# Main convolution loop: evacuation of the direct bands split between VectorE and ScalarE, one read semaphore per bank group, and VectorE's trip reordered

A Trainium2 kernel in raw Bass, reviewed for correctness before it was run.

## The reference

~~~python
import numpy as np
import jax
import jax.numpy as jnp
def _softmax(x, axis=-1):
    return jax.nn.softmax(x, axis=axis)
def _gelu(x):
    return jax.nn.gelu(x, approximate=True)
def _silu(x):
    return jax.nn.silu(x)
def _sigmoid(x):
    return jax.nn.sigmoid(x)
def _layernorm(x, axis=-1, eps=1e-5):
    m = jnp.mean(x, axis=axis, keepdims=True)
    v = jnp.var(x, axis=axis, keepdims=True)
    return (x - m) / jnp.sqrt(v + eps)
def _scatter_add(tgt, idx, src, axis=0):
    return tgt.at[idx].add(src)
def _segment_sum(src, seg, n):
    return jax.ops.segment_sum(src, seg, n)
kernel_name = 'mk_conv_preact_d1_conv_nchw64_f793cb'
def setup_inputs(seed: int = 0):
    np.random.seed(seed)
    _w = jnp.asarray
    def _rec_inputs():
        import jax
        import jax.numpy as jnp
        _gk = jax.random.key(seed)
        x = -0.0002091 + 1 * jax.random.normal(jax.random.fold_in(_gk, 1), (8, 64, 224, 224), jnp.float32)
        return x
    x = _rec_inputs()
    def _L0_conv_setup():
        import jax, jax.numpy as jnp
        import numpy as np
        B, C, H, W = (8, 64, 224, 224)
        C3 = 3 * C
        DEC_LO = [-0.07576571478927333, -0.02963552764599851, 0.49761866763201545, 0.8037387518059161, 0.29785779560527736, -0.09921954357684722, -0.012603967262037833, 0.0322231006040427]
        DEC_HI = [-0.0322231006040427, -0.012603967262037833, 0.09921954357684722, 0.29785779560527736, -0.8037387518059161, 0.49761866763201545, 0.02963552764599851, -0.07576571478927333]
        _MX = [0, 0, 6, 0, 0, 1, 1, 4, 5, 1, 3, 0, 0, 0, 3, 2]
        _MY = [0, 1, 0, 5, 2, 0, 2, 0, 0, 6, 0, 4, 6, 3, 5, 2]
        _S = H // 7
        def _dct_filter(h, w, mapper_x, mapper_y, channel):
            cp = channel // len(mapper_x)
            def basis(u, n):
                b = np.cos(np.pi * u * (np.arange(n) + 0.5) / n) / np.sqrt(n)
                return b * np.sqrt(2.0) if u != 0 else b
            filt = np.zeros((channel, h, w), np.float32)
            for i, (u, v) in enumerate(zip(mapper_x, mapper_y)):
                filt[i * cp:(i + 1) * cp] = np.outer(basis(u, h), basis(v, w))
            return jnp.asarray(filt)
        DCT_LOW = _dct_filter(H, W, [u * _S for u in _MX], [v * _S for v in _MY], C)
        DCT_HIGH = _dct_filter(H, W, [u * _S for u in _MX], [v * _S for v in _MY], C3)
        def _circ(x, filt, dil, axis):
            return sum((fk * jnp.roll(x, -k * dil, axis=axis) for k, fk in enumerate(filt)))
        def _swt2_level3(a):
            for dil in (1, 2):
                a = _circ(_circ(a, DEC_LO, dil, 1), DEC_LO, dil, 2)
            d = 4
            aL = _circ(a, DEC_LO, d, 1)
            aH = _circ(a, DEC_HI, d, 1)
            cA = _circ(aL, DEC_LO, d, 2)
            cH = _circ(aL, DEC_HI, d, 2)
            cV = _circ(aH, DEC_LO, d, 2)
            cD = _circ(aH, DEC_HI, d, 2)
            return (cA, cH, cV, cD)
        def conv3x3(x, w, b):
            y = jax.lax.conv_general_dilated(x, w, (1, 1), ((1, 1), (1, 1)), dimension_numbers=('NCHW', 'OIHW', 'NCHW'))
            return y + b[None, :, None, None]
        def conv1x1(x, w, b):
            return jnp.einsum('oc,nchw->nohw', w, x) + b[None, :, None, None]
        def _attention(x, dctw, Wd, bd, Wa, ba, W1, W2):
            y = jnp.sum(conv1x1(x, Wd, bd) * dctw[None], axis=(2, 3))
            scale = jax.nn.sigmoid(jax.nn.relu(y @ W1.T) @ W2.T)
            return conv1x1(x, Wa, ba) * scale[:, :, None, None]
        key = jax.random.key(seed)
        ks = jax.random.split(key, 17)
        def nrm(k, shape, scale=1.0):
            return (jax.random.normal(k, shape) * scale).astype(jnp.float32)
        return {'x': nrm(ks[0], (B, C, H, W)), 'W_id': nrm(ks[1], (C, C, 3, 3), 1 / np.sqrt(C * 9)), 'b_id': nrm(ks[2], (C,), 0.01), 'W_dl': nrm(ks[3], (C, C), 1 / np.sqrt(C)), 'b_dl': nrm(ks[4], (C,), 0.01), 'W_al': nrm(ks[5], (C, C), 1 / np.sqrt(C)), 'b_al': nrm(ks[6], (C,), 0.01), 'W1_low': nrm(ks[7], (C // 16, C), 1 / np.sqrt(C)), 'W2_low': nrm(ks[8], (C, C // 16), 1 / np.sqrt(C // 16)), 'W_dh': nrm(ks[9], (C3, C3), 1 / np.sqrt(C3)), 'b_dh': nrm(ks[10], (C3,), 0.01), 'W_ah': nrm(ks[11], (C3, C3), 1 / np.sqrt(C3)), 'b_ah': nrm(ks[12], (C3,), 0.01), 'W1_high': nrm(ks[13], (C3 // 16, C3), 1 / np.sqrt(C3)), 'W2_high': nrm(ks[14], (C3, C3 // 16), 1 / np.sqrt(C3 // 16)), 'W_enc': nrm(ks[15], (C, 4 * C, 3, 3), 1 / np.sqrt(4 * C * 9)), 'b_enc': nrm(ks[16], (C,), 0.01)}
    _L0_conv_all = _L0_conv_setup()
    _L0_conv_in = {k: v for k, v in _L0_conv_all.items() if k in ('W_id', 'b_id', 'W_dl', 'b_dl', 'W_al', 'b_al', 'W1_low', 'W2_low', 'W_dh', 'b_dh', 'W_ah', 'b_ah', 'W1_high', 'W2_high', 'W_enc', 'b_enc', )}
    del _L0_conv_all
    return {
        "x": x,
        "L0_conv_W_id": _L0_conv_in["W_id"],
        "L0_conv_b_id": _L0_conv_in["b_id"],
        "L0_conv_W_dl": _L0_conv_in["W_dl"],
        "L0_conv_b_dl": _L0_conv_in["b_dl"],
        "L0_conv_W_al": _L0_conv_in["W_al"],
        "L0_conv_b_al": _L0_conv_in["b_al"],
        "L0_conv_W1_low": _L0_conv_in["W1_low"],
        "L0_conv_W2_low": _L0_conv_in["W2_low"],
        "L0_conv_W_dh": _L0_conv_in["W_dh"],
        "L0_conv_b_dh": _L0_conv_in["b_dh"],
        "L0_conv_W_ah": _L0_conv_in["W_ah"],
        "L0_conv_b_ah": _L0_conv_in["b_ah"],
        "L0_conv_W1_high": _L0_conv_in["W1_high"],
        "L0_conv_W2_high": _L0_conv_in["W2_high"],
        "L0_conv_W_enc": _L0_conv_in["W_enc"],
        "L0_conv_b_enc": _L0_conv_in["b_enc"],
    }
def reference(x, L0_conv_W_id, L0_conv_b_id, L0_conv_W_dl, L0_conv_b_dl, L0_conv_W_al, L0_conv_b_al, L0_conv_W1_low, L0_conv_W2_low, L0_conv_W_dh, L0_conv_b_dh, L0_conv_W_ah, L0_conv_b_ah, L0_conv_W1_high, L0_conv_W2_high, L0_conv_W_enc, L0_conv_b_enc):
    import jax
    import jax.numpy as jnp
    def _L0_conv_ref(x, W_id, b_id, W_dl, b_dl, W_al, b_al, W1_low, W2_low, W_dh, b_dh, W_ah, b_ah, W1_high, W2_high, W_enc, b_enc):
        import jax, jax.numpy as jnp
        import numpy as np
        B, C, H, W = (8, 64, 224, 224)
        C3 = 3 * C
        DEC_LO = [-0.07576571478927333, -0.02963552764599851, 0.49761866763201545, 0.8037387518059161, 0.29785779560527736, -0.09921954357684722, -0.012603967262037833, 0.0322231006040427]
        DEC_HI = [-0.0322231006040427, -0.012603967262037833, 0.09921954357684722, 0.29785779560527736, -0.8037387518059161, 0.49761866763201545, 0.02963552764599851, -0.07576571478927333]
        _MX = [0, 0, 6, 0, 0, 1, 1, 4, 5, 1, 3, 0, 0, 0, 3, 2]
        _MY = [0, 1, 0, 5, 2, 0, 2, 0, 0, 6, 0, 4, 6, 3, 5, 2]
        _S = H // 7
        def _dct_filter(h, w, mapper_x, mapper_y, channel):
            cp = channel // len(mapper_x)
            def basis(u, n):
                b = np.cos(np.pi * u * (np.arange(n) + 0.5) / n) / np.sqrt(n)
                return b * np.sqrt(2.0) if u != 0 else b
            filt = np.zeros((channel, h, w), np.float32)
            for i, (u, v) in enumerate(zip(mapper_x, mapper_y)):
                filt[i * cp:(i + 1) * cp] = np.outer(basis(u, h), basis(v, w))
            return jnp.asarray(filt)
        DCT_LOW = _dct_filter(H, W, [u * _S for u in _MX], [v * _S for v in _MY], C)
        DCT_HIGH = _dct_filter(H, W, [u * _S for u in _MX], [v * _S for v in _MY], C3)
        def _circ(x, filt, dil, axis):
            return sum((fk * jnp.roll(x, -k * dil, axis=axis) for k, fk in enumerate(filt)))
        def _swt2_level3(a):
            for dil in (1, 2):
                a = _circ(_circ(a, DEC_LO, dil, 1), DEC_LO, dil, 2)
            d = 4
            aL = _circ(a, DEC_LO, d, 1)
            aH = _circ(a, DEC_HI, d, 1)
            cA = _circ(aL, DEC_LO, d, 2)
            cH = _circ(aL, DEC_HI, d, 2)
            cV = _circ(aH, DEC_LO, d, 2)
            cD = _circ(aH, DEC_HI, d, 2)
            return (cA, cH, cV, cD)
        def conv3x3(x, w, b):
            y = jax.lax.conv_general_dilated(x, w, (1, 1), ((1, 1), (1, 1)), dimension_numbers=('NCHW', 'OIHW', 'NCHW'))
            return y + b[None, :, None, None]
        def conv1x1(x, w, b):
            return jnp.einsum('oc,nchw->nohw', w, x) + b[None, :, None, None]
        def _attention(x, dctw, Wd, bd, Wa, ba, W1, W2):
            y = jnp.sum(conv1x1(x, Wd, bd) * dctw[None], axis=(2, 3))
            scale = jax.nn.sigmoid(jax.nn.relu(y @ W1.T) @ W2.T)
            return conv1x1(x, Wa, ba) * scale[:, :, None, None]
        res = conv3x3(x, W_id, b_id)
        cA, cH, cV, cD = _swt2_level3(x[0])
        cA_t = cA[None]
        high = jnp.stack([cH, cV, cD], axis=1).reshape(1, C3, H, W)
        low_att = _attention(cA_t, DCT_LOW, W_dl, b_dl, W_al, b_al, W1_low, W2_low)
        high_att = _attention(high, DCT_HIGH, W_dh, b_dh, W_ah, b_ah, W1_high, W2_high)
        dmt = jnp.concatenate([low_att, high_att], axis=1)
        out = jax.nn.leaky_relu(conv3x3(dmt, W_enc, b_enc), 0.01)
        return out + res
    def _gn(v, G=32, eps=1e-5):
        B_, C_, H_, W_ = v.shape
        g = v.reshape(B_, G, C_ // G, H_, W_)
        m = jnp.mean(g, axis=(2, 3, 4), keepdims=True)
        s = jnp.var(g, axis=(2, 3, 4), keepdims=True)
        return ((g - m) / jnp.sqrt(s + eps)).reshape(v.shape)
    def _ln_c(v, eps=1e-6):
        m = jnp.mean(v, axis=1, keepdims=True)
        s = jnp.var(v, axis=1, keepdims=True)
        return (v - m) / jnp.sqrt(s + eps)
    def _ln_t(v, eps=1e-5):
        m = jnp.mean(v, axis=-1, keepdims=True)
        s = jnp.var(v, axis=-1, keepdims=True)
        return (v - m) / jnp.sqrt(s + eps)
    def _to_tokens(v):
        B_, C_, H_, W_ = v.shape
        return v.reshape(B_, C_, H_ * W_).transpose(0, 2, 1)
    def _from_tokens(t, like):
        B_, C_, H_, W_ = like.shape
        return t.transpose(0, 2, 1).reshape(B_, C_, H_, W_)
    x = x + _L0_conv_ref(_gn(x), L0_conv_W_id, L0_conv_b_id, L0_conv_W_dl, L0_conv_b_dl, L0_conv_W_al, L0_conv_b_al, L0_conv_W1_low, L0_conv_W2_low, L0_conv_W_dh, L0_conv_b_dh, L0_conv_W_ah, L0_conv_b_ah, L0_conv_W1_high, L0_conv_W2_high, L0_conv_W_enc, L0_conv_b_enc)
    return x
_drawn_inputs = setup_inputs
def setup_inputs(seed=0):
    import zlib
    import numpy as np
    out = dict(_drawn_inputs(seed))
    spreads = {}
    factors = {'L0_conv_b_id': 8.0,
     'L0_conv_b_dl': 5.556,
     'L0_conv_b_al': 29.269,
     'L0_conv_b_ah': 27.209,
     'L0_conv_b_enc': 8.0}
    for name, (base, spread) in spreads.items():
        noise = np.random.default_rng([zlib.crc32(name.encode()), seed]).standard_normal(out[name].shape)
        drawn = base * np.exp(spread * noise) if base else spread * noise
        out[name] = jnp.asarray(drawn.astype(out[name].dtype))
    for name, factor in factors.items():
        out[name] = (out[name] * factor).astype(out[name].dtype)
    return out
~~~

## The kernel before

This version passed the check below.

Parts that the change does not touch are left out, as marked.

~~~python
from collections import namedtuple
from contextlib import ExitStack
import numpy as np
import concourse.bass as bass
from concourse import mybir
ALU = mybir.AluOpType
ACT = mybir.ActivationFunctionType
AX = mybir.AxisListType
F32 = mybir.dt.float32
F16 = mybir.dt.float16
B, C, H, W = 8, 64, 224, 224
HW = H * W
G = 32
P = 128
HALF = H // 2
EPS = 1e-5
TAPS = 9
WP = W + 2
R = 8
NB = HALF // R
RH = R + 2
NT = 2 * W
XS = 3
NREC = HALF // 2
MINIMAL = (2, 4, 6, 8, 10, 12, 13)
DIRECT = tuple(b for b in range(NB) if b not in MINIMAL)
NSET = 6
VR = 2 * R
LB = B - 1
CR = 8
NCH = HALF // CR
PER = CR // 2
ER = 8
NE = H // ER
EH = ER + 2
CH = 4
NTILE = W // 4
NI = 6
NODES = [0.0, 0.75, -0.75, 1.5, -1.5]
STEP = 0.75
VW = NI * NTILE
MN = CH * NTILE
EN = ER * W // 2
D_EVEN_AT = 6952
SMALL_AT = 14136
KEPT = HALF - 7 * (1 + 2 + 4)
CG = 8
NGR = C // CG
HR = HALF
GS = 2 * CG * HALF
SX = CR * W
ROWS = HR * P
DEC_LO = [-0.07576571478927333, -0.02963552764599851, 0.49761866763201545, 0.8037387518059161,
          0.29785779560527736, -0.09921954357684722, -0.012603967262037833, 0.0322231006040427]
DEC_HI = [-0.0322231006040427, -0.012603967262037833, 0.09921954357684722, 0.29785779560527736,
          -0.8037387518059161, 0.49761866763201545, 0.02963552764599851, -0.07576571478927333]
MX = [0, 0, 6, 0, 0, 1, 1, 4, 5, 1, 3, 0, 0, 0, 3, 2]
MY = [0, 1, 0, 5, 2, 0, 2, 0, 0, 6, 0, 4, 6, 3, 5, 2]
NK = len(MX)
NF = 7
SUM_L = float(np.sum(DEC_LO) ** 3)
SUM_H = float(np.sum(DEC_LO) ** 2 * np.sum(DEC_HI))
NG = 2 * NF
NS1 = 2 * H + NG
SUBBAND = [1, 2, 3]
# ... lines 66 to 68 left out
def input_transform():
# ... lines 70 to 72 left out
    wanted = np.array([[float(j == m + k) for j in range(NI)] for m in range(4) for k in range(3)])
    b = np.linalg.lstsq(system, wanted, rcond=None)[0]
    b[np.abs(b) < 1e-12] = 0.0
    b[5] /= STEP ** 3
    return b
def constants():
# ... lines 79 to 94 left out
    for t in range(NTILE):
        for j in range(NI):
            if 0 <= 4 * t - 1 + j < W:
                fw[:, 0, :, t] += low[4 * t - 1 + j][:, None] * bt[:, j]
                fw[:, 1, :, t] += high[4 * t - 1 + j][:, None] * bt[:, j]
    fw = fw.reshape(H, 2 * VW)
    fw_hi = fw.astype(np.float16)
# ... lines 102 to 136 left out
def conv_preact(nc, t, out):
    x = t["x"]
    scratch = nc.dram_tensor("row_filtered", (2, HALF, H, P), F32, kind="Internal").ap()
    with ExitStack() as top:
        def sb(stack, name, shape, dt=F32):
            return stack.enter_context(nc.sbuf_tensor(name, shape, dt))
        def sem(stack, name):
            return stack.enter_context(nc.semaphore(name))
        ps = top.enter_context(nc.psum_tensor("ps", [P, 8, 512], F32))
# ... lines 146 to 266 left out
def before_maps(nc, x, t, scratch, psum, sb, sem, rows, rows_out, step_in, xg, pool_of, spot, u_sum, mv, names, c3, partner, fw, halo, s_in,
# ... lines 268 to 270 left out
    with ExitStack() as s1:
# ... lines 272 to 348 left out
        CUT = (0, 6 * C, 9 * C)
        LAST = 3
# ... lines 351 to 361 left out
        FIRST = 24
# ... lines 363 to 366 left out
        def sync(sp):
# ... lines 368 to 391 left out
            for n in names:
                sp.dma_start(c3[n][(slice(None),) * len(t[n].shape)], t[n]).then_inc(consts_in, 16)
            for k in range(NGR, 2 * NGR):
                g = k - NGR
# ... lines 396 to 422 left out
            sp.wait_ge(rows_out[0], 32)
            for lane in (0, 32):
                sp.dma_start(b32[lane:lane + 6, :], brow.rearrange("a k y i e -> a (k y) (i e)")).then_inc(b32_in, 16)
            for u in range(2):
                sp.wait_ge(first_split, 2 + u)
# ... lines 428 to 545 left out
        def scalar(act):
            def excite():
# ... lines 548 to 550 left out
                act.wait_ge(sig_done, 2)
                act.activation(was_low, c3["wa_low"][:, :], ACT.Identity, scale=sg[0:C, 0:1]).then_inc(was_ready, 1)
                act.activation(bs[0:C, 0:1], c3["ba"][0:C, 0:1], ACT.Identity, scale=sg[0:C, 0:1]).then_inc(was_ready, 1)
                for g in range(2):
                    act.activation(was_high[:, g, :], c3["wa_high"][:, g, :], ACT.Identity, scale=sg[:, 1 + g:2 + g])\
                       .then_inc(was_ready, 1)
                    act.activation(bs[:, 1 + g:2 + g], c3["ba"][:, 1 + g:2 + g], ACT.Identity, scale=sg[:, 1 + g:2 + g])\
                       .then_inc(was_ready, 1)
            def bias():
# ... lines 560 to 600 left out
        def vector(dve):
# ... lines 602 to 622 left out
            def mean():
                dve.wait_ge(mean_done, 1)
                step(dve.tensor_reduce(pair[:, 0, :], small[:, 0:C].rearrange("p (g a) -> p g a", a=2), AX.X, ALU.add))
                step(dve.tensor_scalar(gmean[:, :, :], spread(pair[:, 0, :]), 0.5 / HALF, None, ALU.mult))
                dve.wait_ge(aggregated, C)
                step(dve.tensor_tensor(dev[:, 1, :], mv[:, :, 0], gm[0:HALF, :], ALU.subtract))
# ... lines 629 to 638 left out
            def second_project():
# ... lines 640 to 652 left out
                step(dve.tensor_tensor(scale, root[:, :], newt[:, 0:1], ALU.mult))
                step(dve.tensor_scalar(tn[:, :], tc[:, :], norm_all[0:C, 0, 0:1], None, ALU.mult))
                tv = tn[:, :].rearrange("c (a u b v) -> c a u b v", a=2, u=NF, b=2)
                so = sk[:, :, :].rearrange("c (a b) k -> c a b k", a=2)
                for k in range(NK):
                    ins = dve.tensor_copy(so[:, :, :, k], tv[:, :, MX[k], :, MY[k]])
                ins.then_inc(s_ready, 1)
                dve.tensor_scalar(diag[:, 0, :], c3["ident"][0:C, :], norm_all[0:C, 0, 0:1], None, ALU.mult)\
                   .then_inc(diag_ready, 1)
                step(dve.tensor_tensor(shift, neg_m[:, :], scale, ALU.mult))
                dve.tensor_scalar(diag[:, 1, :], c3["ident"][0:C, :], norm_all[0:C, 0, 1:2], None, ALU.mult)\
                   .then_inc(diag_ready, 1)
                step(dve.tensor_tensor(yb[:, :], c3["bd"][:, :], c3["dsum"][:, :], ALU.mult))
            def weigh():
# ... lines 667 to 674 left out
                dve.tensor_copy(scale_row[:, :], small[:, 2 * C:3 * C]).then_inc(row_ready, 1)
                dve.tensor_scalar(bias_row[:, 0, :], small[:, 3 * C:4 * C], SUM_L, None, ALU.mult).then_inc(row_ready, 1)
                dve.tensor_scalar(bias_row[:, 1, :], small[:, 3 * C:4 * C], SUM_H, None, ALU.mult).then_inc(row_ready, 1)
            def squeeze():
                dve.wait_ge(z_done, 1)
                dve.tensor_scalar(z[0:4, 0:1], low_bank[0:4, 256:257], 0.0, None, ALU.max).then_inc(z_ready, 1)
                dve.tensor_scalar(z[0:12, 1:2], low_bank[0:12, 257:258], 0.0, None, ALU.max).then_inc(z_ready, 1)
            def excite():
                dve.memset(inside[:, :, :, :], 0.0).then_inc(ends_set, 1)
# ... lines 684 to 726 left out
            for k in range(4):
# ... lines 728 to 734 left out
                if k == 2:
                    dve.wait_ge(wmax_all, 1)
                    dve.tensor_scalar(w_max[:, :], wmx[:, 1:2], 1e-30, None, ALU.max)
                todo = [(g, c) for g in measured_in[k] for c in range(CG)]
                for c in range(C):
# ... lines 740 to 795 left out
def encoder(nc, x, t, scratch, rows_last, rows_out, step_in, ps, psum, sb, sem, top, weff, u32, b32, bn, b16, shift, inside, e_max, einv, b_id, early, e_map,
# ... lines 797 to 799 left out
    with ExitStack() as s4:
        d = [d_even, sb(s4, "d_odd", [P, 2, EH, 2, VW], F16)]
        CHR, CHN = CR // 2, 2 * NCH
# ... lines 803 to 831 left out
        FIRST = EH - 1
        NCK = CHN * LB
        CPS = 8
        NU = 2 * NE
        PAIRS = ((1, 2), (3, 4), (0, 5))
# ... lines 837 to 855 left out
        LATE = (ROWS - 2 * SX) // EN
# ... lines 857 to 899 left out
        def tensor(pe):
# ... lines 901 to 927 left out
            def add_bias(o, i, row):
                j, v = (0, 1, 2, None, None, 3)[i], 1 if i == NI - 1 else 0
                o = o.rearrange("p (r t) -> p r t", t=NTILE)
                column = slice(0, 0) if i in (1, 2) else slice(NTILE - 1, NTILE) if v else slice(0, 1)
# ... lines 932 to 997 left out
        def scalar(act):
# ... lines 999 to 1007 left out
            def put(step):
# ... lines 1009 to 1012 left out
                for k in range(4):
                    ins = act.activation(o[:, k, :], z_of(step)[:, k, :], ACT.Identity, scale=e_max[:, k:k + 1], bias=b_id[:, 0:1])
                ins.then_inc(map_done, 1)
            def scale(step):
# ... lines 1017 to 1024 left out
                for k in (3, 1, 2):
                    ins = act.activation(side[:, k, :], ab[:, k % 2, 1, :], ACT.Identity, scale=2.0 ** k, bias=shift[:, k:k + 1])
                ins.then_inc(scaled, 1)
            def positive(step):
                act.wait_ge(z_done, step + 1)
                act.activation(side_of(step), z_of(step), ACT.Relu, scale=99.0).then_inc(pos_done, 1)
            def copy_second(step):
# ... lines 1032 to 1034 left out
                if step == 0:
                    act.wait_ge(shift_set, 4)
                act.activation(ab[:, 1, :, :], ps[:, 5:7, MN:2 * MN], ACT.Identity, bias=shift[:, 0:1]).then_inc(second_copied, 1)
            def high_weights(g):
                act.activation(of_nodes(weff[0], g), of_nodes(u32, g), ACT.Identity, scale=einv[:, 0:1]).then_inc(weights_high, 1)
            def full_weights(g):
                act.activation(of_nodes(u32, g), of_nodes(u32, g), ACT.Identity, scale=einv[:, 0:1]).then_inc(weights_full, 1)
            def bias():
                act.wait_ge(cleared, 3)
                act.activation(bw[0:6, :, :].rearrange("p i e -> p (i e)"), b32[0:6, :], ACT.Identity, scale=einv[0:6, 0:1])
                act.activation(b16[32:38, :], b32[32:38, :], ACT.Identity, scale=einv[32:38, 0:1])
                act.activation(bn[0:38, :], b32[0:38, :], ACT.Identity, scale=einv[0:38, 0:1]).then_inc(bias_high, 1)
            def inner_bias():
                act.wait_ge(bias_summed, 1)
# ... lines 1049 to 1262 left out
def main(nc, x, t, out, ps, psum, sb, sem, top, pool_of, early, e_map, partner, mv_all, norm_all, w_max, unit):
    HI_N, V_N = RH * WP // 2, VR * WP // 2
    SET_N, TMP_N = NSET * 3 * C, NSET * 3 * C // 2
    with ExitStack() as s5:
# ... lines 1267 to 1279 left out
        AT_R = AT_W0 + SET_N
        AT_S = AT_R + B * C
# ... lines 1282 to 1291 left out
        ident = lanes_of[:, 0:C]
        inv, m_out, r_out, v_one, v_half, v_neg, neg_two, mean, mean_r, mean_r2 = [lanes_of[:, C + B * k:C + B * k + B] for k in range(10)]
        diag = early[0:C, RH * W:RH * W + B * C].rearrange("p (i e) -> p i e", i=B)
        r_rows = pooled(AT_R, B * C).rearrange("p (i e) -> p i e", i=B)
        v_hi = f16_rows(early[:, 0:V_N], VR)
        stage = [carve(4 * NT).rearrange("p (s g n) -> p s g n", s=2, g=2) for k in range(2)]
        v_lo = f16_rows(carve(V_N), VR)
        wt = [weights_of(pooled(AT_W0, SET_N)), weights_of(carve(SET_N))]
        made = carve(TMP_N).rearrange("p (s k e) -> p s k e", s=NSET // 2, k=3)
        e_rows = e_map[:, 0:NE * EN].rearrange("p (r b g q w) -> p r b g q w", r=2, b=NB, g=2, q=2)
        g_bank = [ps[:, 2 * g:2 * g + 2, 0:NT] for g in range(2)]
        a_bank, b_bank = ps[:, 4:6, 0:NT], ps[:, 6:8, 0:NT]
        small = [SMALL_AT]
        def tiny(n):
            small[0] += n
            assert small[0] <= C * W
            return pool_of[:, small[0] - n:small[0]]
        quad = tiny(8 * LB).rearrange("p (a j k) -> p a j k", a=4, k=2)
        gsum = tiny(2 * LB).rearrange("p (k j) -> p k j", k=2)
        gmean, gvar, half7, root = [tiny(LB) for _ in range(4)]
        dev, dev2 = [tiny(4 * LB).rearrange("p (a j) -> p a j", a=4) for _ in range(2)]
        newt = tiny(2 * LB).rearrange("p (k j) -> p k j", k=2)
        x_in = [sem(top, f"x_in{i}") for i in range(XS)]
        weights_in = sem(top, "weights_in")
        pads_set = sem(top, "pads_set5")
        v_pads_set = sem(top, "v_pads_set")
        dummies_set = sem(top, "dummies_set")
        filled = sem(top, "filled")
        edge = sem(top, "edge")
        hi_ready = sem(top, "hi_ready")
        full_ready = sem(top, "full_ready")
        split_done = sem(top, "split_done")
        sums_ready = sem(top, "sums_ready")
        diffs_ready = sem(top, "diffs_ready")
        sums_hi = sem(top, "sums_hi")
        sums_split = sem(top, "sums_split")
        diffs_hi = sem(top, "diffs_hi")
        banks_set = sem(top, "banks_set")
        g_seeded = sem(top, "g_seeded")
        g_done = sem(top, "g_done")
        g_read = sem(top, "g_read")
        a_seeded = sem(top, "a_seeded")
        m2_done = sem(top, "m2_done")
        twice_ready = sem(top, "twice_ready")
        m1_done = sem(top, "m1_done")
        b_seeded = sem(top, "b_seeded")
        even_done = sem(top, "even_done")
        odd_done = sem(top, "odd_done")
        even_read = sem(top, "even_read")
        odd_read = sem(top, "odd_read")
        stored = [sem(top, f"stored{i}") for i in range(2)]
        partners_done = sem(top, "partners_done5")
        chain = sem(top, "chain")
        var_ready = sem(top, "var_ready5")
        root_ready = sem(top, "root_ready5")
        normed = sem(top, "normed")
        sets_made = sem(top, "sets_made")
        rows_spread = sem(top, "rows_spread")
        building = sem(top, "building")
        built = sem(top, "built")
        TOP, BOTTOM = 0, NB - 1
        up, dn = slice(0, C), slice(C, P)
        ND, NW = B * len(DIRECT), B * len(MINIMAL)
        def direct(j):
            return divmod(j, len(DIRECT))[0], DIRECT[j % len(DIRECT)]
        def minimal(j):
            return divmod(j, len(MINIMAL))[0], MINIMAL[j % len(MINIMAL)]
        def place_d(j):
            return 2 * j - 1 if j else 0
        def place_w(j):
            return min(2 * j + 2, ND + NW - 1)
        def band_at(k):
            return minimal(k // 2 - 1 + k % 2) if k == ND + NW - 1 or k and k % 2 == 0 else direct((k + 1) // 2)
        def fill_of(i, b):
            if b == TOP:
                return 2 * i if i else 1
            return 2 * i + 3 if i < B - 1 else 2 * B
        def load(sp, k):
            if k >= ND + NW:
                return
            i, b = band_at(k)
# ... lines 1373 to 1385 left out
        def weights_load(sp):
            for s in range(2):
                sp.dma_start(base[C * s:C * s + C, 0:3, :, :].rearrange("p s k e -> p (s k) e"), t["w_id"]).then_inc(weights_in, 16)
            sp.dma_start(ident, t["ident"]).then_inc(weights_in, 16)
        def lane(v, i):
            return v[:, i:i + 1]
        def high(act, j):
            i, b = direct(j)
            k = place_d(j)
            landed(act, k)
            if b == TOP:
                act.wait_ge(filled, fill_of(i, b))
            if j >= 2:
                act.wait_ge(g_done, 2 * j - 2)
            act.activation(x_hi[j % 2][:, :, 1:1 + W], xs[k % XS].rearrange("p (r w) -> p r w", w=W), ACT.Identity,
                           scale=norm_all[:, i, 0:1], bias=norm_all[:, i, 1:2]).then_inc(hi_ready, 1)
        def full(act, j):
            i, b = direct(j)
            v = xs[place_d(j) % XS]
            act.activation(v, v, ACT.Identity, scale=norm_all[:, i, 0:1], bias=norm_all[:, i, 1:2]).then_inc(full_ready, 1)
        def split(dve, j):
            i, b = direct(j)
            p = j % 2
            dve.wait_ge(hi_ready, j + 1)
            dve.wait_ge(full_ready, j + 1)
            ins = dve.tensor_tensor(x_lo[p][:, :, 1:1 + W], xs[place_d(j) % XS].rearrange("p (r w) -> p r w", w=W),
                                    x_hi[p][:, :, 1:1 + W], ALU.subtract)
            if b == TOP:
                ins.then_inc(edge, 1)
                dve.wait_ge(edge, i + 1)
                dve.memset(x_hi[p][up, 0, :], 0.0)
                ins = dve.memset(x_lo[p][up, 0, :], 0.0)
            ins.then_inc(split_done, 1)
        def seed_direct(act, j, g):
            i, b = direct(j)
            if j:
                act.wait_ge(g_read, 2 * j - 1 + g)
            act.activation(g_bank[g], e_rows[:, :, b, g, :, :].rearrange("p r q w -> p r (q w)"), ACT.Identity,
                           scale=lane(r_out, i), bias=lane(mean_r, i)).then_inc(g_seeded, 1)
        def first_seed(act):
            act.wait_ge(banks_set, 1)
            for g in range(2):
                seed_direct(act, 0, g)
        def pads(dve):
            for p in range(2):
                for buf in (x_hi[p], x_lo[p]):
                    dve.memset(buf[:, :, 0:1], 0.0)
                    dve.memset(buf[:, :, WP - 1:WP], 0.0).then_inc(pads_set, 1)
        def dummies(dve):
            dve.memset(half7, -0.5).then_inc(dummies_set, 1)
        def norms(dve):
            count = [0]
            def step(ins):
                count[0] += 1
                ins.then_inc(chain, 1)
                dve.wait_ge(chain, count[0])
            dve.wait_ge(partners_done, 1)
            step(dve.tensor_copy(quad[:, 1:4, :, :].rearrange("p a j b -> p a (j b)"),
                                 psum[7][:, 0:6 * LB].rearrange("p (a n) -> p a n", a=3)))
            step(dve.tensor_copy(quad[:, 0, :, :], mv_all[:, :, :]))
            step(dve.tensor_reduce(gsum[:, 0, :], quad[:, :, :, 0].rearrange("p a j -> p j a"), AX.X, ALU.add))
            step(dve.tensor_scalar(gmean[:, :], gsum[:, 0, :], 0.25, None, ALU.mult))
            for a in range(4):
                ins = dve.tensor_tensor(dev[:, a, :], quad[:, a, :, 0], gmean[:, :], ALU.subtract)
            step(ins)
            step(dve.tensor_tensor(dev2[:, :, :], dev[:, :, :], dev[:, :, :], ALU.mult))
            step(dve.tensor_tensor(dev[:, :, :], dev2[:, :, :], quad[:, :, :, 1], ALU.add))
            step(dve.tensor_reduce(gsum[:, 1, :], dev[:, :, :].rearrange("p a j -> p j a"), AX.X, ALU.add))
            dve.tensor_scalar(gvar[:, :], gsum[:, 1, :], 0.25, EPS, ALU.mult, ALU.add).then_inc(var_ready, 1)
            dve.wait_ge(root_ready, 1)
            step(dve.tensor_tensor(newt[:, 0, :], root[:, :], root[:, :], ALU.mult))
# ... lines 1457 to 1460 left out
            step(dve.reciprocal(inv, norm_all[:, :, 0]))
            step(dve.tensor_scalar(m_out, inv, w_max[:, 0:1], None, ALU.max))
            dve.scalar_tensor_tensor(mean, norm_all[:, :, 1], -1.0, inv, ALU.mult, ALU.mult)
            step(dve.reciprocal(r_out, m_out))
            dve.tensor_scalar(neg_two, mean, -2.0, None, ALU.mult)
            dve.tensor_tensor(mean_r, mean, r_out, ALU.mult)
            step(dve.tensor_tensor(v_one, inv, r_out, ALU.mult))
            dve.tensor_scalar(mean_r2, mean_r, 2.0, None, ALU.mult)
            dve.tensor_scalar(v_half, v_one, 0.5, None, ALU.mult)
            dve.tensor_scalar(v_neg, v_one, -0.5, None, ALU.mult)
            dve.wait_ge(weights_in, 48)
            for i in range(B):
                ins = dve.tensor_scalar(diag[:, i, :], ident[0:C, :], r_out[0:C, i:i + 1], None, ALU.mult)
            ins.then_inc(normed, 1)
        def partners(pe):
# ... lines 1476 to 1486 left out
        def sets(pool):
# ... lines 1488 to 1494 left out
            pool.wait_ge(weights_in, 48)
            step(pool.tensor_scalar(of(5), of(2), -1.0, None, ALU.mult))
            step(pool.tensor_tensor(of(3), of(0), of(2), ALU.add))
            step(pool.tensor_tensor(of(4), of(3), of(1), ALU.subtract))
            step(pool.tensor_tensor(of(3), of(3), of(1), ALU.add))
            step(pool.tensor_scalar(of(4), of(4), 0.5, None, ALU.mult))
            step(pool.tensor_scalar(of(3), of(3), 0.5, None, ALU.mult))
        def build_part(dve, i, h):
            n = 10 * i + 1 + 5 * h
# ... lines 1504 to 1511 left out
            for s, a in (((1, v_one),), ((0, v_half), (1, v_neg)))[h]:
                ins = dve.scalar_tensor_tensor(v[:, s, 1, :], ident, lane(a, i), v[:, s, 1, :], ALU.mult, ALU.add)
            ins.then_inc(building, 1)
            dve.wait_ge(building, n + 2)
# ... lines 1516 to 1538 left out
        def row(pe, j, g, ky):
            i, b = direct(j)
            return product(pe, i, ky, (x_hi[j % 2], x_lo[j % 2]), lambda k: slice(4 * k + 2 * g + ky, 4 * k + 2 * g + ky + 2), 2 * g, ky == 2)
        def first_direct(pe, j):
            pe.wait_ge(split_done, place_d(j) + 1)
            pe.wait_ge(g_seeded, 2 * j + 1)
            if direct(j)[1] == TOP:
                pe.wait_ge(building, 10 * direct(j)[0] + 11)
            row(pe, j, 0, 0)
            row(pe, j, 0, 1)
        def middle_direct(pe, j):
            row(pe, j, 0, 2).then_inc(g_done, 1)
            pe.wait_ge(g_seeded, 2 * j + 2)
            row(pe, j, 1, 0)
        def last_direct(pe, j):
            row(pe, j, 1, 1)
            row(pe, j, 1, 2).then_inc(g_done, 1)
        def sums_product(pe, j, s, rows_of):
            return product(pe, minimal(j)[0], s, (v_hi, v_lo), rows_of, 4, False)
        def product_m2(pe, j):
            pe.wait_ge(sums_split, j + 1)
            pe.wait_ge(a_seeded, j + 1)
            sums_product(pe, j, 4, lambda k: slice(12 + 2 * k, 14 + 2 * k)).then_inc(m2_done, 1)
        def product_m1(pe, j):
            pe.wait_ge(twice_ready, j + 1)
            sums_product(pe, j, 3, lambda k: slice(8 + 2 * k, 10 + 2 * k)).then_inc(m1_done, 1)
        def product_m0(pe, j):
            pe.wait_ge(b_seeded, j + 1)
            pe.wait_ge(split_done, place_w(j) + 1)
            product(pe, minimal(j)[0], 0, (v_hi, v_lo), lambda k: slice(4 * k, 4 * k + 3, 2), 4, True).then_inc(even_done, 1)
        def product_m3(pe, j):
            product(pe, minimal(j)[0], 5, (v_hi, v_lo), lambda k: slice(4 * k + 1, 4 * k + 4, 2), 6, True).then_inc(odd_done, 1)
        def conv_first(pe):
            pe.wait_ge(pads_set, 4)
            first_direct(pe, 0)
            middle_direct(pe, 0)
        def conv_rest(pe):
            clear(pe, x_hi[0].rearrange("p r w -> p (r w)"), range(4, 8))
            last_direct(pe, 0)
        def edges(pool):
            pool.memset(xs[0][up, 0:W], 0.0).then_inc(filled, 1)
        def root_of(pool):
            pool.wait_ge(dummies_set, 1)
            pool.wait_ge(var_ready, 1)
            pool.tensor_tensor(root, gvar, half7, ALU.pow).then_inc(root_ready, 1)
        def sync(sp):
            def store(i, b, p):
                for s in range(2):
                    for k in range(2):
                        row0 = HALF * s + R * b + 4 * k
                        sp.dma_start(out[i, :, row0:row0 + 4, :].rearrange("c h w -> c (h w)"),
                                     stage[p][C * k:C * k + C, s, :, :].rearrange("c g n -> c (g n)")).then_inc(stored[p], 16)
            def store_direct(j):
                sp.wait_ge(g_read, 2 * j + 2)
                store(*direct(j), 0)
            def store_minimal(j):
                sp.wait_ge(even_read, j + 1)
                sp.wait_ge(odd_read, 2 * j + 2)
                store(*minimal(j), 1)
            load(sp, 3)
            load(sp, 4)
            for q in range(NW):
                store_direct(q)
                if q:
                    store_minimal(q - 1)
                load(sp, 2 * q + 5)
                load(sp, 2 * q + 6)
            store_minimal(NW - 1)
            for p in range(2):
                sp.wait_ge(stored[p], 64 * ND)
        def scalar(act):
            def diffs_high(j):
                i, b = minimal(j)
                act.wait_ge(diffs_ready, j + 1)
                if j:
                    act.wait_ge(odd_done, j)
                act.activation(v_hi[:, 0:R, 1:1 + W], xs[place_w(j) % XS][:, 0:R * W].rearrange("p (r w) -> p r w", w=W), ACT.Identity,
                               scale=norm_all[:, i, 0:1]).then_inc(diffs_hi, 1)
            def sums_high(j):
                i, b = minimal(j)
                act.wait_ge(sums_ready, j + 1)
                if j:
                    act.wait_ge(m1_done, j)
                act.activation(v_hi[:, R:VR, 1:1 + W], sums.rearrange("p (r w) -> p r w", w=W), ACT.Identity,
                               scale=norm_all[:, i, 0:1]).then_inc(sums_hi, 1)
            def double(j):
                i, b = minimal(j)
                act.wait_ge(m2_done, j + 1)
                if j:
                    act.wait_ge(b_seeded, j)
                act.activation(twice, a_bank, ACT.Identity, scale=-2.0, bias=lane(mean_r2, i)).then_inc(twice_ready, 1)
            def even_rows(j):
                i, b = minimal(j)
                act.wait_ge(even_done, j + 1)
                if j:
                    act.wait_ge(stored[1], 64 * j)
                act.activation(stage[1][:, :, :, 0:W], a_bank.rearrange("p r (g w) -> p r g w", g=2), ACT.Identity,
                               scale=lane(m_out, i)).then_inc(even_read, 1)
            def seed_minimal(j):
                i, b = minimal(j)
                if j:
                    act.wait_ge(even_read, j)
                act.activation(a_bank.rearrange("p r (g w) -> p r g w", g=2), e_rows[:, :, b, :, 0, :], ACT.Identity,
                               scale=lane(r_out, i), bias=lane(mean_r, i)).then_inc(a_seeded, 1)
            act.wait_ge(banks_set, 2)
            for q in range(-1, NW):
                if q >= 0:
                    diffs_high(q)
                if q >= 0 and q + 2 < ND:
                    high(act, q + 2)
                if q >= 0:
                    double(q)
                if q >= 0 and q + 2 < ND:
                    full(act, q + 2)
                if q + 2 < ND:
                    seed_direct(act, q + 2, 0)
                if q + 1 < NW:
                    sums_high(q + 1)
                if q >= 0:
                    even_rows(q)
                if q + 1 < NW:
                    seed_minimal(q + 1)
                if q + 2 < ND:
                    seed_direct(act, q + 2, 1)
        def vector(dve):
            def neighbour_sums(j):
                i, b = minimal(j)
                k = place_w(j)
                landed(dve, k)
                if b == BOTTOM:
                    dve.wait_ge(filled, fill_of(i, b))
                v = xs[k % XS].rearrange("p (r w) -> p r w", w=W)
                odd, even = v[:, 1:R:2, :], v[:, 2:R + 1:2, :]
                half = [sums[:, CH * W * h:CH * W * h + CH * W].rearrange("p (r w) -> p r w", w=W) for h in range(2)]
                dve.scalar_tensor_tensor(half[0], odd, lane(neg_two, i), even, ALU.add, ALU.add)
                dve.tensor_tensor(half[1], even, odd, ALU.subtract).then_inc(sums_ready, 1)
            def differences(j):
                v = xs[place_w(j) % XS]
                dve.wait_ge(sums_ready, j + 1)
                dve.tensor_tensor(v[:, 0:R * W], v[:, 0:R * W], v[:, 2 * W:RH * W], ALU.subtract).then_inc(diffs_ready, 1)
            def sums_low(j):
                i, b = minimal(j)
                dve.wait_ge(sums_hi, j + 1)
                dve.scalar_tensor_tensor(v_lo[:, R:VR, 1:1 + W], sums.rearrange("p (r w) -> p r w", w=W), norm_all[:, i, 0:1],
                                         v_hi[:, R:VR, 1:1 + W], ALU.mult, ALU.subtract).then_inc(sums_split, 1)
            def diffs_low(j):
                i, b = minimal(j)
                dve.wait_ge(diffs_hi, j + 1)
                dve.scalar_tensor_tensor(v_lo[:, 0:R, 1:1 + W], xs[place_w(j) % XS][:, 0:R * W].rearrange("p (r w) -> p r w", w=W),
                                         norm_all[:, i, 0:1], v_hi[:, 0:R, 1:1 + W], ALU.mult, ALU.subtract).then_inc(split_done, 1)
            def read_direct(j, g):
                i, b = direct(j)
                if j:
                    dve.wait_ge(stored[0], 64 * j)
                dve.wait_ge(g_done, 2 * j + g + 1)
                dve.tensor_scalar(stage[0][:, :, g, :], g_bank[g], lane(m_out, i), None, ALU.mult).then_inc(g_read, 1)
            def seed_odd(j):
                dve.wait_ge(m1_done, j + 1)
                dve.wait_ge(twice_ready, j + 1)
                if j:
                    dve.wait_ge(odd_read, 2 * j)
                dve.tensor_tensor(b_bank, a_bank, twice, ALU.add).then_inc(b_seeded, 1)
            def odd_rows(j):
                i, b = minimal(j)
                dve.wait_ge(odd_done, j + 1)
                if j:
                    dve.wait_ge(stored[1], 64 * j)
                for r in range(2):
                    dve.scalar_tensor_tensor(stage[1][:, r, :, W:NT], b_bank[:, r, :].rearrange("p (g w) -> p g w", g=2), lane(m_out, i),
                                             e_rows[:, r, b, :, 1, :], ALU.mult, ALU.add).then_inc(odd_read, 1)
            dve.wait_ge(banks_set, 2)
            for q in range(-1, NW):
                if q > 0:
                    odd_rows(q - 1)
                if q >= 0:
                    diffs_low(q)
                if q + 1 < NW:
                    neighbour_sums(q + 1)
                i, b = direct(q + 1) if q + 1 < ND else (B, 0)
                if i + 1 < B and b in DIRECT[2:4]:
                    build_part(dve, i + 1, DIRECT.index(b) - 2)
                if q + 1 < ND:
                    read_direct(q + 1, 0)
                if q >= 0 and q + 2 < ND:
                    split(dve, q + 2)
                if q >= 0:
                    seed_odd(q)
                if q + 1 < NW:
                    differences(q + 1)
                    sums_low(q + 1)
                if q + 1 < ND:
                    read_direct(q + 1, 1)
            odd_rows(NW - 1)
        def tensor(pe):
            pe.wait_ge(v_pads_set, 4)
            for q in range(NW):
                j = q + 1
                if j < ND:
                    first_direct(pe, j)
                product_m2(pe, q)
                if j < ND:
                    middle_direct(pe, j)
                product_m1(pe, q)
                if j < ND:
                    last_direct(pe, j)
                product_m0(pe, q)
                product_m3(pe, q)
        def gpsimd(pool):
            for buf in (v_hi, v_lo):
                pool.memset(buf[:, :, 0:1], 0.0).then_inc(v_pads_set, 1)
                pool.memset(buf[:, :, WP - 1:WP], 0.0).then_inc(v_pads_set, 1)
            def fill_top(i):
                k = place_d(len(DIRECT) * i)
                pool.wait_ge(split_done, k - XS + 1)
                pool.memset(xs[k % XS][up, 0:W], 0.0).then_inc(filled, 1)
            def fill_bottom(i):
                k = place_w(len(MINIMAL) * i + len(MINIMAL) - 1)
                pool.wait_ge(split_done, k - XS + 1)
                pool.tensor_copy(xs[k % XS][dn, (RH - 1) * W:RH * W], mean[dn, i:i + 1].broadcast_to((C, W))).then_inc(filled, 1)
            for i in range(B):
                if i + 1 < B:
                    fill_top(i + 1)
                fill_bottom(i)
        ahead = Ahead(load=load, weights_load=weights_load, dummies=dummies, pads=pads, norms=norms, spread=spread, build=build,
                      normed=lambda act: act.wait_ge(normed, 1), high=high, full=full, split=split, edges=edges, root=root_of, partners=partners,
                      sets=sets, spread_rows=spread_rows, clear=clear, first_seed=first_seed, conv_first=conv_first, conv_rest=conv_rest)
        return Programs(sync, tensor, scalar, vector, gpsimd), ahead
def kernel(**inputs):
# ... lines 1767 to 1796 left out
    tensors = {k[3:]: nc.dram_tensor(k, v.shape, mybir.dt.from_np(v.dtype), kind="ExternalInput").ap()
               for k, v in arrays.items()}
    out = nc.dram_tensor("out", (B, C, H, W), F32, kind="ExternalOutput").ap()
# ... lines 1800 to 1803 left out
~~~

## The change

The change takes half of the direct-band PSUM evacuation off VectorE. VectorE still scales group 0 into `stage[0]`, while a new ScalarE step `read_second` scales group 1 just before ScalarE seeds that group again. `g_read` becomes two semaphores, one per group, because two engines now raise it, and the store waits on both. VectorE also forms the next minimal band's `neighbour_sums` before `diffs_low`, so that ScalarE gets the sums earlier.

~~~diff
--- before.py
+++ after.py
@@ -1328,9 +1328,9 @@
         diffs_hi = sem(top, "diffs_hi")
         banks_set = sem(top, "banks_set")
         g_seeded = sem(top, "g_seeded")
         g_done = sem(top, "g_done")
-        g_read = sem(top, "g_read")
+        g_read = [sem(top, f"g_read{g}") for g in range(2)]
         a_seeded = sem(top, "a_seeded")
         m2_done = sem(top, "m2_done")
         twice_ready = sem(top, "twice_ready")
         m1_done = sem(top, "m1_done")
@@ -1418,9 +1418,9 @@
             ins.then_inc(split_done, 1)
         def seed_direct(act, j, g):
             i, b = direct(j)
             if j:
-                act.wait_ge(g_read, 2 * j - 1 + g)
+                act.wait_ge(g_read[g], j)
             act.activation(g_bank[g], e_rows[:, :, b, g, :, :].rearrange("p r q w -> p r (q w)"), ACT.Identity,
                            scale=lane(r_out, i), bias=lane(mean_r, i)).then_inc(g_seeded, 1)
         def first_seed(act):
             act.wait_ge(banks_set, 1)
@@ -1588,9 +1588,10 @@
                         row0 = HALF * s + R * b + 4 * k
                         sp.dma_start(out[i, :, row0:row0 + 4, :].rearrange("c h w -> c (h w)"),
                                      stage[p][C * k:C * k + C, s, :, :].rearrange("c g n -> c (g n)")).then_inc(stored[p], 16)
             def store_direct(j):
-                sp.wait_ge(g_read, 2 * j + 2)
+                for g in range(2):
+                    sp.wait_ge(g_read[g], j + 1)
                 store(*direct(j), 0)
             def store_minimal(j):
                 sp.wait_ge(even_read, j + 1)
                 sp.wait_ge(odd_read, 2 * j + 2)
@@ -1633,8 +1634,14 @@
                 if j:
                     act.wait_ge(stored[1], 64 * j)
                 act.activation(stage[1][:, :, :, 0:W], a_bank.rearrange("p r (g w) -> p r g w", g=2), ACT.Identity,
                                scale=lane(m_out, i)).then_inc(even_read, 1)
+            def read_second(j):
+                i, b = direct(j)
+                if j:
+                    act.wait_ge(stored[0], 64 * j)
+                act.wait_ge(g_done, 2 * j + 2)
+                act.activation(stage[0][:, :, 1, :], g_bank[1], ACT.Identity, scale=lane(m_out, i)).then_inc(g_read[1], 1)
             def seed_minimal(j):
                 i, b = minimal(j)
                 if j:
                     act.wait_ge(even_read, j)
@@ -1657,8 +1664,10 @@
                 if q >= 0:
                     even_rows(q)
                 if q + 1 < NW:
                     seed_minimal(q + 1)
+                if q + 1 < ND:
+                    read_second(q + 1)
                 if q + 2 < ND:
                     seed_direct(act, q + 2, 1)
         def vector(dve):
             def neighbour_sums(j):
@@ -1685,14 +1694,14 @@
                 i, b = minimal(j)
                 dve.wait_ge(diffs_hi, j + 1)
                 dve.scalar_tensor_tensor(v_lo[:, 0:R, 1:1 + W], xs[place_w(j) % XS][:, 0:R * W].rearrange("p (r w) -> p r w", w=W),
                                          norm_all[:, i, 0:1], v_hi[:, 0:R, 1:1 + W], ALU.mult, ALU.subtract).then_inc(split_done, 1)
-            def read_direct(j, g):
+            def read_first(j):
                 i, b = direct(j)
                 if j:
                     dve.wait_ge(stored[0], 64 * j)
-                dve.wait_ge(g_done, 2 * j + g + 1)
-                dve.tensor_scalar(stage[0][:, :, g, :], g_bank[g], lane(m_out, i), None, ALU.mult).then_inc(g_read, 1)
+                dve.wait_ge(g_done, 2 * j + 1)
+                dve.tensor_scalar(stage[0][:, :, 0, :], g_bank[0], lane(m_out, i), None, ALU.mult).then_inc(g_read[0], 1)
             def seed_odd(j):
                 dve.wait_ge(m1_done, j + 1)
                 dve.wait_ge(twice_ready, j + 1)
                 if j:
@@ -1709,26 +1718,24 @@
             dve.wait_ge(banks_set, 2)
             for q in range(-1, NW):
                 if q > 0:
                     odd_rows(q - 1)
+                if q + 1 < NW:
+                    neighbour_sums(q + 1)
                 if q >= 0:
                     diffs_low(q)
-                if q + 1 < NW:
-                    neighbour_sums(q + 1)
                 i, b = direct(q + 1) if q + 1 < ND else (B, 0)
                 if i + 1 < B and b in DIRECT[2:4]:
                     build_part(dve, i + 1, DIRECT.index(b) - 2)
                 if q + 1 < ND:
-                    read_direct(q + 1, 0)
+                    read_first(q + 1)
                 if q >= 0 and q + 2 < ND:
                     split(dve, q + 2)
                 if q >= 0:
                     seed_odd(q)
                 if q + 1 < NW:
                     differences(q + 1)
                     sums_low(q + 1)
-                if q + 1 < ND:
-                    read_direct(q + 1, 1)
             odd_rows(NW - 1)
         def tensor(pe):
             pe.wait_ge(v_pads_set, 4)
             for q in range(NW):
~~~

## The check

The check is the build for the chip, then a run in the instruction-level simulator with its race detector on. The run must end, and the outputs must be finite and agree with the reference within bounds. The ways it can end:

A. it passes
B. a data race: two accesses to the same memory (SBUF, PSUM or DRAM) that nothing orders, a PSUM bank conflict among them
C. a semaphore race: a wait that different increments can meet, or an increment or clear that is not ordered with a wait and can change what the wait sees
D. deadlock or hang: instructions wait on each other for ever, whether the build finds the cycle, the simulator stops, or the run times out
E. NaN or inf turns up in an output or on the way
F. wrong values: finite, but they differ from the reference by more than the check allows
G. a read of memory that was never written or still holds another tile's data, or an access out of bounds
H. the build refuses the kernel: no space, an operand or instruction that the hardware rules do not allow, or a check of the builder such as low-precision accumulation
I. the chip stops the program with an error

## The review, before the run

There are 56 direct and 56 minimal bands (ND = NW = 56). The ScalarE and VectorE loops run q = -1..55.

**`g_read[0]`, `g_read[1]`.** Only `read_first` raises the first and only `read_second` raises the second, once per j in 0..55.
- `seed_direct(j, g)` waits `g_read[g] >= j`, which is the read of band j-1.
- `store_direct(j)` waits j+1 on both.
- With one shared counter, each wait would have counted both engines' reads. The split avoids that.

**`g_bank[1]` (banks 2 and 3).**
- TensorE finishes it at g_done 2j+2, and `read_second` waits `g_done, 2 * j + 2`.
- The next writer is `seed_direct(j+1, 1)` on ScalarE, after `g_read[1] >= j+1`.
- TensorE re-enters the bank only after `g_seeded, 2 * j + 2` of its own band.
- VectorE now touches only banks 0-1 and 4-7. The PSUM page of the Trainium skill forbids two engines in one bank and quadrant at once. Every pair here has a wait between its two accesses.

**`stage[0]`.**
- Both readers wait `stored[0] >= 64*j`. A store is four DMAs of 16, and store j cannot issue before both reads of j, so 64*j can only mean that stores 0..j-1 have landed.
- First use by ScalarE: `seed_direct(1, 0)` has already waited for `read_first(0)`, and `read_second(0)` waits g_done 2. ScalarE therefore inherits VectorE's ordering against earlier tenants of that memory.

**Deadlock, ScalarE trip q.**
- `read_second(q+1)` follows `even_rows(q)`. That step needs `product_m0(q)`, which TensorE issues after `last_direct(q+1)`, so g_done 2q+4 is already met.
- Its stored[0] wait needs store q, which needs `read_first(q)` and `read_second(q)`, both from trip q-1.
- `seed_direct(q+2, 0)` needs `read_first(q+1)`, which VectorE issues before `split(q+2)` and without depending on it.
- At q = -1, `read_second(0)` needs `conv_rest`, which needs the first seeds and splits.

**`neighbour_sums(q+1)` ahead of `diffs_low(q)`.**
- It needs load 2q+4, whose slot held band 2q+1, direct band q+1. That band's `split` ran in trip q-1 (at q = 0, before the loop) and brings split_done to 2q+2.
- `load`'s own wait is not shown, but `fill_bottom` uses `k - XS + 1` = 2q+2, and the same rule fits the slots.
- Last band: k = 111 reuses the slot of k = 108, minimal 53, released at split_done 109 in trip 53. Its sums run in trip 54.
- `diffs_low(q)` still precedes `split(q+2)`, so split_done keeps its order.

**`sums`, the place of least trust.**
- `sums_low(q)` reads it and `neighbour_sums(q+1)` overwrites it, both on VectorE.
- Previously `read_direct(q,1)`, then `seed_direct(q+1,1)`, then `diffs_high(q)` and the wait in `diffs_low(q)` ordered them through semaphores. That chain is gone. At q = 0 the two are adjacent, apart from the wait in `landed`.
- What remains is a write after a read on one in-order engine. The VectorE page of the Trainium skill warns about a same-engine read after write, which is the opposite direction.
- The passing version already relies on this on ScalarE. `high` reads an `xs` slot and `full` overwrites it in place, with no wait that depends on `high`.
- ScalarE's own read of `sums` is ordered, because `sums_low(q)` waited `sums_hi, j + 1`.

**Waits that VectorE lost (g_done 2j+2).**
- `split(q+2)` overwrites `x_lo` only after hi_ready, and `high` waited g_done 2q+2.
- `sums_low` is covered by `m1_done` through `sums_high`.
- `diffs_low` is covered by `odd_done` through `diffs_high`.
- `build_part` follows `odd_rows(q-1)`, whose odd_done puts TensorE past the image that last used that weight buffer.

**Shapes and numerics.**
- `stage[0][:, :, 1, :]` and `g_bank[1]` are both [128, 2, 448] fp32.
- Identity with a per-partition scale is the form `even_rows` already uses, and `m_out` is ready before `normed`.

**Build.** One more semaphore is allocated. The whole total is not visible, and neither are the omitted lines that might name `g_read`. Every visible use is converted.

Chances: A 83%, B 8%, C 1%, D 3%, E 0.5%, F 1.5%, G 0.5%, H 2%, I 0.5%.

Forecast: A

## The result

The version failed with a data race.

~~~text
RaceCondition: Single-core race (core 0)
WRITE(pool_of) without proper synchronization with prior op READ(pool_of) which is DVE instruction #1240, but this WRITE is only synchronized with DVE instructions through #1238.
Prior Instruction I-39055 : DVE TensorScalarPtr wait:S[sums_hi]>=1 out=[dt.float16@tail_set+13457:[[18720, 128], [226, 8], [1, 224]]] in=[dt.float32@pool_of_set+12006:[[14336, 128], [1, 1792]], dt.float32@norm_all_set:[[16, 128], [1, 1]], dt.float16@big_set+1809:[[57344, 128], [226, 8], [1, 224]]] op0=AluOpType.mult reverse0=False op1=AluOpType.subtract reverse1=False apply_transpose=False is_tensor_scalar_addr=False is_scalar_tensor_tensor=True is_tensor_tensor_scan=False negate_second_output=False  update:S[sums_split]++1
Current Instruction I-39057 : DVE TensorScalarPtr wait:S[x_in1]>=64 out=[dt.float32@pool_of_set+12006:[[14336, 128], [1, 896]]] in=[dt.float32@pool_of_set+2464:[[14336, 128], [448, 4], [1, 224]], dt.float32@pool_of_set+13912:[[14336, 128], [1, 1]], dt.float32@pool_of_set+2688:[[14336, 128], [448, 4], [1, 224]]] op0=AluOpType.add reverse0=False op1=AluOpType.add reverse1=False apply_transpose=False is_tensor_scalar_addr=False is_scalar_tensor_tensor=True is_tensor_tensor_scan=False negate_second_output=False 
~~~

## The repair

A later version passed the same check. Against the failing version:

~~~diff
--- before.py
+++ after.py
@@ -1667,18 +1667,20 @@
                     seed_minimal(q + 1)
                 if q + 1 < ND:
                     read_second(q + 1)
                 if q + 2 < ND:
                     seed_direct(act, q + 2, 1)
         def vector(dve):
             def neighbour_sums(j):
                 i, b = minimal(j)
                 k = place_w(j)
+                if j:
+                    dve.wait_ge(sums_split, j)
                 landed(dve, k)
                 if b == BOTTOM:
                     dve.wait_ge(filled, fill_of(i, b))
                 v = xs[k % XS].rearrange("p (r w) -> p r w", w=W)
                 odd, even = v[:, 1:R:2, :], v[:, 2:R + 1:2, :]
                 half = [sums[:, CH * W * h:CH * W * h + CH * W].rearrange("p (r w) -> p r w", w=W) for h in range(2)]
                 dve.scalar_tensor_tensor(half[0], odd, lane(neg_two, i), even, ALU.add, ALU.add)
                 dve.tensor_tensor(half[1], even, odd, ALU.subtract).then_inc(sums_ready, 1)
             def differences(j):
~~~

## Why

The fault lies in the reuse of `sums` on VectorE. `sums_low(q)` reads all 1792 elements of it. `neighbour_sums(q+1)` then overwrites it, starting with 896 elements through `half[0]`.

The message names the first such pair. The prior instruction waits `S[sums_hi]>=1` and updates `sums_split`. `sums_low(j)` waits `sums_hi, j + 1`, so this is `sums_low(0)`. The current instruction writes the first half of the same range, 896 elements at +12006. It reads at +2464 and +2688, the odd and even rows of the slot behind `x_in1`. That is `neighbour_sums(1)`: `place_w(1)` is 4, and 4 mod 3 is 1.

In the failing order VectorE's trip q = -1 issues `neighbour_sums(0)`, `read_first(0)`, `differences(0)` and `sums_low(0)`. Trip q = 0 skips `odd_rows` and starts with `neighbour_sums(1)`, so the write directly follows the read.

The number #1238 fits a count of the code. If #1240 is `sums_low(0)`, then #1239 is `differences(0)` and #1238 is `read_first(0)`. ScalarE's `seed_direct(1, 0)` waits `g_read[0]` for `read_first(0)`, and ScalarE then issues `sums_high(0)`. So the `sums_hi` wait of `sums_low(0)` carries order back to VectorE through `read_first(0)`, and nothing carries it further. The wait on `x_in1` does not help. The load's own wait is left out, but the slot's earlier tenant was split before this loop.

The passing version had a path through other engines. VectorE issued `sums_low(q)` and then `read_direct(q, 1)`, which raised `g_read`. ScalarE's `seed_direct(q+1, 1)` waited for that, and `diffs_high(q)` followed it on ScalarE. VectorE's `diffs_low(q)` then waited `diffs_hi, j + 1`, and only after it came `neighbour_sums(q+1)`.

The change cuts this path in two places:

- `read_second` moves the second read to ScalarE, so VectorE raises nothing after `sums_low(q)` that returns to it in time.
- `neighbour_sums(q+1)` moves ahead of `diffs_low(q)`, so the returning wait comes too late in any case.

By the printed waits, either edit alone would already lose the order (not run). With the old placement kept, `diffs_hi` would reach back only to `differences(q)`, one instruction short. With the old `read_direct(q, 1)` kept, its return through `diffs_low(q)` would come after the write. Later trips add `odd_rows(q-1)`, whose `odd_done` wait concerns the band before and does not cover `sums_low(q)` either.

The repair is one guard in `neighbour_sums`: `if j:` and `dve.wait_ge(sums_split, j)`. Only `sums_low` raises `sums_split`, and `sums_low(j-1)` brings it to j on completion. The write of band j therefore waits for the last VectorE read of the buffer. ScalarE's read in `sums_high(j-1)` was already ordered, because `sums_low(j-1)` waited for `sums_hi`. The wait cannot block for ever, since its raiser stands earlier in VectorE's own order. This orders the two accesses for real and does not merely quiet the checker. The repair has no other lines. The split of `g_read`, `read_second` and the new VectorE order all remain in the version that passes.

The evidence does not settle which rule the checker applies within one engine. On ScalarE, `full` overwrites the `xs` slot that `high` read, with no visible wait for `high`, and the passing versions were not refused for it.

## On a chip

Nothing shown settles whether this does harm on a chip. The VectorE page of the Trainium skill measures stale data for a read after a write without a semaphore between two consecutive Vector instructions, and gives no measurement for a write after a read between two instructions. If the later write did overtake the earlier read, `sums_low` would form wrong low halves without any error.

## The review in hindsight

The review found the exact pair, the lost chain and the adjacency at q = 0, called it the place of least trust, and still chose A with 8% on B. The step that went wrong is "What remains is a write after a read on one in-order engine", taken as safe because the page's warning concerns "the opposite direction". Silence about that direction was treated as an ordering.

The second support was "The passing version already relies on this on ScalarE". That carried a tolerance seen on another engine over to these VectorE instructions.

The code held a closer precedent. `differences` begins with `dve.wait_ge(sums_ready, j + 1)`, although `neighbour_sums`, on the same engine, raises that semaphore. `differences` overwrites seven of the eight `xs` rows that `neighbour_sums` read, so this kernel guards this very hazard on VectorE with a self-wait, even with other instructions between. `sums` had no such guard, and the chain that stood in for it had just been removed.

## What to carry to other kernels

When an instruction moves to another engine, or two steps of one engine swap places, list the orderings that the old semaphore path gave by accident, including those between two instructions of one engine. For each buffer reused on that engine, ask which wait covers its last read before the next write. The race detector here refused a write after a read on VectorE that only program order separated, so check that some wait before such a write covers the completion of the read, as the repair's wait on `sums_split` does.
